# A change to a kernel

A Trainium2 kernel in raw Bass for eight cores. Each change is traced through the code before it is run; then its result is given, and at the end why.

## The inputs

From the reference program:

~~~python
kernel_name = 'mk_prb_d1_jaxref_2048_e792ce'
def setup_inputs(seed: int = 0):
    np.random.seed(seed)
    _w = jnp.asarray
    def _L0_attn_setup():
        import jax, jax.numpy as jnp
        import numpy as np
        BSZ, T, D, N, R = (2, 2048, 2048, 16, 128)
        key = jax.random.key(seed)
        ks = jax.random.split(key, 5)
        x = jax.random.normal(ks[0], (BSZ, T, D), dtype=jnp.float32)
        W_xproj = jax.random.normal(ks[1], (R + 2 * N, D), dtype=jnp.float32) * 0.02
        W_dt = jax.random.normal(ks[2], (D, R), dtype=jnp.float32) * 0.02
        b_dt = jnp.exp(jax.random.uniform(ks[3], (D,), minval=np.log(0.001), maxval=np.log(0.1)).astype(jnp.float32))
        A_log = jax.random.normal(ks[4], (D, N), dtype=jnp.float32) * 0.01
        D_param = jnp.ones((D,), dtype=jnp.float32)
        return {'x': x, 'W_xproj': W_xproj, 'W_dt': W_dt, 'b_dt': b_dt, 'A_log': A_log, 'D_param': D_param}
    _L0_attn_in = _L0_attn_setup()
    def _L0_ffn_setup():
        import jax, jax.numpy as jnp
        import numpy as np
        @jax.custom_vjp
        def ste_sign(x):
            return jnp.sign(x)
        def _ste_fwd(x):
            return (jnp.sign(x), None)
        def _ste_bwd(_, g):
            return (g,)
        ste_sign.defvjp(_ste_fwd, _ste_bwd)
        D_MODEL = 2048
        D_HIDDEN = 8192
        key = jax.random.key(seed)
        k_x, k_up, k_dn = jax.random.split(key, 3)
        x = jax.random.normal(k_x, (2, 2048, D_MODEL), dtype=jnp.float32)
        up_weight = jax.random.normal(k_up, (D_HIDDEN, D_MODEL), dtype=jnp.float32) * 0.02
        down_weight = jax.random.normal(k_dn, (D_MODEL, D_HIDDEN), dtype=jnp.float32) * 0.02
        up_scale = jnp.ones((D_HIDDEN,), dtype=jnp.float32)
        down_scale = jnp.ones((D_MODEL,), dtype=jnp.float32)
        output_scale = jnp.ones((1,), dtype=jnp.float32)
        return {'x': x, 'up_weight': up_weight, 'down_weight': down_weight, 'up_scale': up_scale, 'down_scale': down_scale, 'output_scale': output_scale}
    _L0_ffn_in = _L0_ffn_setup()
    _d = {
        "L0_attn_x": _L0_attn_in["x"],
        "L0_attn_W_xproj": _L0_attn_in["W_xproj"],
        "L0_attn_W_dt": _L0_attn_in["W_dt"],
        "L0_attn_b_dt": _L0_attn_in["b_dt"],
        "L0_attn_A_log": _L0_attn_in["A_log"],
        "L0_attn_D_param": _L0_attn_in["D_param"],
        "L0_ffn_up_weight": _L0_ffn_in["up_weight"],
        "L0_ffn_down_weight": _L0_ffn_in["down_weight"],
        "L0_ffn_up_scale": _L0_ffn_in["up_scale"],
        "L0_ffn_down_scale": _L0_ffn_in["down_scale"],
        "L0_ffn_output_scale": _L0_ffn_in["output_scale"],
    }
    _x0 = _d["L0_attn_x"]
    _d["L0_attn_x"] = jax.random.normal(jax.random.fold_in(jax.random.key(seed), 1), (16, 2048, 2048), dtype=_x0.dtype)
    del _x0
    return _d
~~~

## The kernel

This version passes the check below.

~~~python
import numpy as np
import ml_dtypes
from contextlib import ExitStack
import concourse.bass as bass
import concourse.mybir as mybir
from concourse.bass_utils import run_bass_kernel_spmd
F32 = mybir.dt.float32
BF16 = mybir.dt.bfloat16
AF = mybir.ActivationFunctionType
ALU = mybir.AluOpType
AX = mybir.AxisListType
B_CORE = 2
T = 2048
D = 2048
N = 16
HID = 8192
TT = 512
NT = (B_CORE * T) // TT
SEQ = T // TT
NDC = D // 128
NJ = HID // 128
UPT = NJ + 64
STEPS = NT * NDC
NPOS = STEPS * N
NU = NT * UPT
LA = 3
LB = 4
NWR = 3
NLD = 3
P0 = 6
class Sem:
    def __init__(self, stack, nc, name):
        self.h = stack.enter_context(nc.semaphore(name))
        self.name = name
        self.n = 0
def build_nc():
    nc = bass.Bass("TRN2", target_bir_lowering=False)
    def dram(name, shape, dt, kind):
        return nc.dram_tensor(name, shape, dt, kind=kind).ap()
    x_d = dram("x", [B_CORE * T, D], F32, "ExternalInput")
    wx_d = dram("wx", [128, NDC * 160], F32, "ExternalInput")
    wdt_d = dram("wdt", [128, D], F32, "ExternalInput")
    alog_d = dram("alog", [128, NDC * N], F32, "ExternalInput")
    bdt_d = dram("bdt", [128, NDC], F32, "ExternalInput")
    dpar_d = dram("dpar", [128, NDC], F32, "ExternalInput")
    usc_d = dram("usc", [128, NJ], F32, "ExternalInput")
    dsc_d = dram("dsc", [128, NDC], F32, "ExternalInput")
    osc_d = dram("osc", [128, 1], F32, "ExternalInput")
    w_d = dram("w", [UPT, 128, 2048], F32, "ExternalInput")
    idf_d = dram("identf", [128, 128], F32, "ExternalInput")
    idb_d = dram("identb", [128, 128], BF16, "ExternalInput")
    cv_d = dram("cvals", [128, 3], F32, "ExternalInput")
    out_d = dram("out", [B_CORE * T, D], F32, "ExternalOutput")
    scr_w = dram("scr_w", [UPT, 128, 2048], BF16, "Internal")
    scr_x = dram("scr_x", [NT, NDC, 128, TT], BF16, "Internal")
    scr_bc = dram("scr_bc", [NT, 32 * TT], BF16, "Internal")
    scr_z = dram("scr_z", [B_CORE * T, D], F32, "Internal")
    stk = ExitStack()
    def sb(name, shape, dt):
        return stk.enter_context(nc.sbuf_tensor(name, shape, dt))
    def pst(name, shape, dt):
        return stk.enter_context(nc.psum_tensor(name, shape, dt))
    with stk:
        xn = sb("xn", [128, NDC * TT], BF16)
        bct = sb("bct", [128, 32 * TT], BF16)
        hid = sb("hid", [128, NJ * TT], BF16)
        h_t = sb("h", [128, 4 * TT], F32)
        acc = sb("acc", [128, 2 * 4 * TT], F32)
        Bu = sb("Bu", [128, LB * TT], F32)
        delta = sb("delta", [128, 2 * TT], F32)
        u_t = sb("u", [128, TT], F32)
        xc = sb("xc", [128, 2 * TT], BF16)
        ld = sb("ld", [128, NLD * 1024], F32)
        xnt = sb("xnt", [128, 2 * 512], BF16)
        dx = sb("dx", [128, TT], F32)
        xz = sb("xz", [128, 2 * TT], F32)
        zf = sb("zf", [128, 2 * TT], F32)
        f_t = sb("f", [128, TT], F32)
        wr = sb("wr", [128, NWR * 2048], BF16)
        wx_sb = sb("wx_sb", [128, NDC * 160], BF16)
        wdt_sb = sb("wdt_sb", [128, D], BF16)
        negA = sb("negA", [128, NDC * N], F32)
        st = sb("st", [128, NDC * N], F32)
        dr = sb("dr", [128, 2 * TT], BF16)
        bc = sb("bc", [32, TT], BF16)
        bdt_sb = sb("bdt_sb", [128, NDC], F32)
        dpar_sb = sb("dpar_sb", [128, NDC], F32)
        usc_sb = sb("usc_sb", [128, NJ], F32)
        dsos = sb("dsos", [128, NDC], F32)
        osc_sb = sb("osc_sb", [128, 1], F32)
        cv_sb = sb("cv_sb", [128, 3], F32)
        idf = sb("idf", [128, 128], F32)
        idb = sb("idb", [128, 128], BF16)
        ln = sb("ln", [128, 64], F32)
        ps_dA = pst("ps_dA", [128, LA * 512], F32)
        ps_f = pst("ps_f", [128, 2 * 512], F32)
        ps_m = pst("ps_m", [128, 512], F32)
        ps_z = pst("ps_z", [128, 512], F32)
        ps_o = pst("ps_o", [128, 512], F32)
        ps_tr = ps_m[:, 0:256].bitcast(BF16)
        def sem(name):
            return Sem(stk, nc, name)
        s_cst = sem("s_cst")
        s_pe, s_act, s_dve, s_pool = sem("s_pe"), sem("s_act"), sem("s_dve"), sem("s_pool")
        s_ld = [sem(f"s_ld{i}") for i in range(NLD)]
        s_wr = [sem(f"s_wr{i}") for i in range(NWR)]
        s_ws = [sem(f"s_ws{i}") for i in range(NWR)]
        s_xs, s_bs = sem("s_xs"), sem("s_bs")
        s_xc = [sem("s_xc0"), sem("s_xc1")]
        s_bct = [sem(f"s_bct{i}") for i in range(4)]
        s_xz = [sem("s_xz0"), sem("s_xz1")]
        s_zs = [sem("s_zs0"), sem("s_zs1")]
        s_zf = [sem("s_zf0"), sem("s_zf1")]
        s_os = [sem("s_os0"), sem("s_os1")]
        PE, ACT, DVE, POOL, SP = nc.tensor, nc.scalar, nc.vector, nc.gpsimd, nc.sync
        held = {}
        def need(eng, *tokens):
            for t in tokens:
                if t is None:
                    continue
                s, v = t
                key = (id(eng), s.name)
                if held.get(key, 0) < v:
                    eng.wait_ge(s.h, v)
                    held[key] = v
        def done(instr, s, k=1):
            instr.then_inc(s.h, k)
            s.n += k
            return (s, s.n)
        def dma(to, of, s):
            return done(SP.dma_start(to, of), s, 16)
        tk = {}
        def past(name, i):
            return tk[name, i] if i >= 0 else None
        tk["wx0"] = dma(ld[:, 0:2048], wx_d[:, 0:2048], s_cst)
        dma(ld[:, 2048:2560], wx_d[:, 2048:2560], s_cst)
        dma(negA[:, :], alog_d[:, :], s_cst)
        dma(bdt_sb[:, :], bdt_d[:, :], s_cst)
        dma(dpar_sb[:, :], dpar_d[:, :], s_cst)
        dma(usc_sb[:, :], usc_d[:, :], s_cst)
        dma(dsos[:, :], dsc_d[:, :], s_cst)
        dma(osc_sb[:, :], osc_d[:, :], s_cst)
        dma(cv_sb[:, :], cv_d[:, :], s_cst)
        dma(idf[:, :], idf_d[:, :], s_cst)
        tk["cst"] = dma(idb[:, :], idb_d[:, :], s_cst)
        ACT.add_instruction(mybir.InstLoadActFuncSet(
            name=nc.get_next_instruction_name(), act_func_set_id=6, ins=[], outs=[]))
        need(ACT, tk["cst"])
        tk["wx"] = done(ACT.copy(wx_sb[:, :], ld[:, 0:2560]), s_act)
        need(SP, tk["wx"])
        tk["wdt_ld"] = dma(ld[:, 0:2048], wdt_d[:, :], s_cst)
        t = done(ACT.activation(negA[:, :], negA[:, :], AF.Exp), s_act)
        need(ACT, t)
        done(ACT.mul(negA[:, :], negA[:, :], cv_sb[:, 2:3]), s_act)
        done(ACT.mul(dsos[:, :], dsos[:, :], osc_sb[:, 0:1]), s_act)
        need(ACT, tk["wdt_ld"])
        tk["wdt"] = done(ACT.copy(wdt_sb[:, :], ld[:, 0:2048]), s_act)
        need(ACT, tk["wdt"])
        hooks = {}
        def at(pos, fn):
            hooks.setdefault(pos, []).append(fn)
        jobs = []
        def job(pos, src, use):
            jobs.append((pos, len(jobs), src, use))
        def set_jobs():
            jobs.sort()
            for i, (pos, _, src, use) in enumerate(jobs):
                slot = i % NLD
                buf = ld[:, slot * 1024:(slot + 1) * 1024]
                def load(i=i, slot=slot, buf=buf, src=src):
                    need(SP, tk["ld_free", i - NLD] if i >= NLD else tk["wdt"])
                    tk["ld", i] = dma(buf, src, s_ld[slot])
                def run(i=i, buf=buf, use=use):
                    need(ACT, tk["ld", i])
                    tk["ld_free", i] = use(buf)
                if i < NLD:
                    at(-1000, load)
                else:
                    at(jobs[i - NLD][0], load)
                at(pos, run)
        def plan_ln(k, base):
            def stat(ts, hf):
                def use(buf):
                    c = ts * 2 + hf
                    need(ACT, past("ln_free", k - 1), tk.get("junk"))
                    t = done(ACT.activation(xnt[:, 0:1024], buf, AF.Square,
                                            accum_out=ln[:, c:c + 1]), s_act)
                    need(ACT, t)
                    tk["junk"] = done(ACT.activation(xnt[:, 0:1024], buf, AF.Copy,
                                                     accum_out=ln[:, 8 + c:9 + c]), s_act)
                    return tk["junk"]
                return use
            for i in range(8):
                ts, hf = i // 2, i % 2
                row = k * TT + ts * 128
                job(base + 84 + 6 * i, x_d[row:row + 128, hf * 1024:(hf + 1) * 1024],
                    stat(ts, hf))
            def chain0():
                need(POOL, tk["junk"])
                a = ln[:, 0:16].rearrange("p (c h) -> p c h", h=2)
                tk["ln_sum"] = done(POOL.tensor_tensor(ln[:, 16:24], a[:, :, 0], a[:, :, 1],
                                                       ALU.add), s_pool)
            def chain1():
                need(ACT, tk["ln_sum"])
                done(ACT.mul(ln[:, 24:28], ln[:, 20:24], -1.0 / D), s_act)
                t = done(ACT.mul(ln[:, 28:32], ln[:, 16:20], 1.0 / D), s_act)
                need(ACT, t)
                tk["ln_m2"] = done(ACT.activation(ln[:, 32:36], ln[:, 24:28], AF.Square), s_act)
            def chain2():
                need(POOL, tk["ln_m2"])
                tk["ln_var"] = done(POOL.tensor_tensor(ln[:, 36:40], ln[:, 28:32], ln[:, 32:36],
                                                       ALU.subtract), s_pool)
            def chain3():
                need(ACT, tk["ln_var"])
                t = done(ACT.activation(ln[:, 40:44], ln[:, 36:40], AF.Ln,
                                        bias=cv_sb[:, 0:1]), s_act)
                need(ACT, t)
                tk["ln_rstd"] = done(ACT.activation(ln[:, 44:48], ln[:, 40:44], AF.Exp,
                                                    scale=cv_sb[:, 1:2]), s_act)
            def chain4():
                need(POOL, tk["ln_rstd"])
                tk["ln_nmr"] = done(POOL.tensor_tensor(ln[:, 48:52], ln[:, 24:28], ln[:, 44:48],
                                                       ALU.mult), s_pool)
            for i, fn in enumerate((chain0, chain1, chain2, chain3, chain4)):
                at(base + 130 + 2 * i, fn)
            spots = [base + 144 + 16 * a + b for a in range(6) for b in (7, 11, 15)]
            def norm(j, buf):
                ts, hf = j // 2, j % 2
                for e in range(2):
                    i = 2 * j + e
                    need(ACT, tk["ln_nmr"], tk["junk"], past("xT", 16 * k + i - 2))
                    tk["xnt", k, i] = done(ACT.activation(
                        xnt[:, e * 512:(e + 1) * 512], buf[:, e * 512:(e + 1) * 512],
                        AF.Identity, scale=ln[:, 44 + ts:45 + ts],
                        bias=ln[:, 48 + ts:49 + ts]), s_act)
                tk["ln_free", k] = tk["xnt", k, 2 * j + 1]
                return tk["xnt", k, 2 * j + 1]
            for j in range(8):
                ts, hf = j // 2, j % 2
                row = k * TT + ts * 128
                job(spots[2 * j] - 2, x_d[row:row + 128, hf * 1024:(hf + 1) * 1024],
                    lambda buf, j=j: norm(j, buf))
            def trans(i):
                need(PE, tk["xnt", k, i], tk.get("m_free"), tk["cst"])
                e = i % 2
                for b in range(4):
                    ins = PE.transpose(ps_tr[:, b * 128:(b + 1) * 128],
                                       xnt[:, e * 512 + b * 128:e * 512 + (b + 1) * 128],
                                       idb[:, :])
                tk["xT", 16 * k + i] = done(ins, s_pe)
            def evict(i):
                ts, g = i // 4, i % 4
                need(ACT, tk["xT", 16 * k + i], past("mm", (k - 1) * UPT + 63),
                     past("xs", k - 1), past("xz_mm", k - 1))
                to = xn[:, :].rearrange("p (c t) -> p c t", c=NDC)[
                    :, g * 4:(g + 1) * 4, ts * 128:(ts + 1) * 128]
                tk["m_free"] = tk["xT_ev", k] = done(
                    ACT.copy(to, ps_tr[:, 0:512].rearrange("p (a b) -> p a b", a=4)), s_act)
            for i in range(16):
                at(spots[i], lambda i=i: trans(i))
                at(spots[i] + 2, lambda i=i: evict(i))
            def xstore():
                need(SP, tk["xT_ev", k])
                tk["xs", k] = dma(scr_x[k].rearrange("c p t -> p c t"),
                                  xn[:, :].rearrange("p (c t) -> p c t", c=NDC), s_xs)
            def proj(lo, hi, to):
                need(PE, tk["xT_ev", k], tk["wx"], tk.get("m_free"))
                for c in range(NDC):
                    ins = PE.matmul(to, wx_sb[:, c * 160 + lo:c * 160 + hi],
                                    xn[:, c * TT:(c + 1) * TT],
                                    start=(c == 0), stop=(c == NDC - 1))
                tk["xz_mm", k] = done(ins, s_pe)
            def get_dr():
                need(ACT, tk["xz_mm", k], past("dmm", 16 * (k - 1) - 1))
                tk["m_free"] = tk["dr", k] = done(
                    ACT.copy(dr[:, (k % 2) * TT:(k % 2 + 1) * TT], ps_m[:, :]), s_act)
            def get_bc():
                need(ACT, tk["xz_mm", k], past("bs", k - 1))
                tk["m_free"] = tk["bc", k] = done(ACT.copy(bc[:, :], ps_m[0:32, :]), s_act)
            def bstore():
                need(SP, tk["bc", k])
                tk["bs", k] = dma(scr_bc[k].rearrange("(r t) -> r t", r=32), bc[:, :], s_bs)
            p = spots[15]
            at(p + 3, xstore)
            at(p + 3, lambda: proj(128, 160, ps_m[0:32, :]))
            at(p + 5, get_bc)
            at(p + 6, bstore)
            at(p + 7, lambda: proj(0, 128, ps_m[:, :]))
            at(p + 9, get_dr)
        def load_bct(k, i):
            if k > 0:
                last = 16 * (16 * k - 1) + (i % 2) * 8 + 7
                need(SP, tk["Bu", last] if i < 2 else tk["w", last])
            need(SP, tk["bs", k])
            tk["bct", k, i] = dma(bct[:, i * 4096:(i + 1) * 4096],
                                  scr_bc[k, i * 4096:(i + 1) * 4096].partition_broadcast(128),
                                  s_bct[i])
        def load_xc(s):
            k, c = divmod(s, NDC)
            need(SP, tk["xs", k], past("dx", s - 2), past("u", s - 2))
            tk["xc", s] = dma(xc[:, (s % 2) * TT:(s % 2 + 1) * TT], scr_x[k, c], s_xc[s % 2])
        def delta_mm(s):
            k, c = divmod(s, NDC)
            need(PE, tk["dr", k], tk["wdt"], tk.get("m_free"))
            tk["dmm", s] = done(PE.matmul(ps_m[:, :], wdt_sb[:, c * 128:(c + 1) * 128],
                                          dr[:, (k % 2) * TT:(k % 2 + 1) * TT],
                                          start=True, stop=True), s_pe)
        def dslot(s):
            return delta[:, (s % 2) * TT:(s % 2 + 1) * TT]
        def softplus(s):
            c = s % NDC
            need(ACT, tk["dmm", s], past("u", s - 2))
            tk["m_free"] = done(ACT.activation(dslot(s), ps_m[:, :], AF.Exp,
                                               bias=bdt_sb[:, c:c + 1]), s_act)
            need(ACT, tk["m_free"])
            tk["delta", s] = done(ACT.activation(dslot(s), dslot(s), AF.Ln, bias=1.0), s_act)
        def get_u(s):
            need(POOL, tk["delta", s], tk["xc", s], past("Bu", N * s - 1))
            tk["u", s] = done(POOL.tensor_tensor(u_t[:, :], dslot(s),
                                                 xc[:, (s % 2) * TT:(s % 2 + 1) * TT],
                                                 ALU.mult), s_pool)
        def get_dx(s):
            c = s % NDC
            need(ACT, tk["xc", s], past("zT", s - 1))
            tk["dx", s] = done(ACT.activation(dx[:, :], xc[:, (s % 2) * TT:(s % 2 + 1) * TT],
                                              AF.Identity, scale=dpar_sb[:, c:c + 1]), s_act)
        def get_dA(g):
            s, n = divmod(g, N)
            col = (s % NDC) * N + n
            need(ACT, tk["delta", s], past("scan", g - LA))
            b = g % LA
            tk["dA", g] = done(ACT.activation(ps_dA[:, b * 512:(b + 1) * 512], dslot(s), AF.Exp,
                                              scale=negA[:, col:col + 1]), s_act)
        def get_Bu(g):
            s, n = divmod(g, N)
            k = s // NDC
            need(POOL, tk["u", s], tk["bct", k, n // 8], past("scan", g - LB))
            b = g % LB
            tk["Bu", g] = done(POOL.tensor_tensor(Bu[:, b * TT:(b + 1) * TT], u_t[:, :],
                                                  bct[:, n * TT:(n + 1) * TT], ALU.mult), s_pool)
        def scan(g):
            s, n = divmod(g, N)
            k, c = divmod(s, NDC)
            col = c * N + n
            need(DVE, tk["dA", g], tk["Bu", g], past("w", g - 4))
            first = 0.0
            if k % SEQ:
                need(DVE, tk["st", g - N * NDC])
                first = st[:, col:col + 1]
            a, b, i = g % LA, g % LB, n % 4
            tk["scan", g] = done(DVE.tensor_tensor_scan(
                h_t[:, i * TT:(i + 1) * TT], ps_dA[:, a * 512:(a + 1) * 512],
                Bu[:, b * TT:(b + 1) * TT], first, ALU.mult, ALU.add), s_dve)
        def after_four(g):
            s, n = divmod(g, N)
            k, c = divmod(s, NDC)
            q = n // 4
            ac = acc[:, (s % 2) * 2048:(s % 2 + 1) * 2048]
            need(DVE, tk["scan", g])
            if k % SEQ != SEQ - 1:
                t = done(DVE.tensor_copy(
                    st[:, c * N + 4 * q:c * N + 4 * q + 4],
                    h_t[:, :].rearrange("p (n t) -> p n t", n=4)[:, :, TT - 1]), s_dve)
                for i in range(4):
                    tk["st", g - 3 + i] = t
                need(DVE, t)
            need(DVE, tk["bct", k, 2 + q // 2], past("zT", s - 2))
            C = bct[:, (16 + 4 * q) * TT:(20 + 4 * q) * TT]
            t = done(DVE.tensor_tensor(ac if q == 0 else h_t[:, :], h_t[:, :], C, ALU.mult),
                     s_dve)
            if q:
                need(DVE, t)
                t = done(DVE.tensor_tensor(ac, ac, h_t[:, :], ALU.add), s_dve)
            for i in range(4):
                tk["w", g - 3 + i] = t
            tk["acc", s] = t
        def load_xz(s):
            k, c = divmod(s, NDC)
            need(SP, past("zs", s - 2))
            tk["xz", s] = dma(
                xz[:, (s % 2) * TT:(s % 2 + 1) * TT].rearrange("p (b c) -> p b c", b=4),
                x_d[k * TT:(k + 1) * TT, c * 128:(c + 1) * 128].rearrange(
                    "(b p) c -> p b c", p=128), s_xz[s % 2])
        def z_trans(s):
            need(PE, tk["acc", s], tk["dx", s], past("z_add", s - 1), tk["cst"])
            ac = acc[:, (s % 2) * 2048:(s % 2 + 1) * 2048]
            src = [dx[:, :]] + [ac[:, i * TT:(i + 1) * TT] for i in range(4)]
            for i, a in enumerate(src):
                for b in range(4):
                    ins = PE.matmul(ps_z[:, b * 128:(b + 1) * 128], a[:, b * 128:(b + 1) * 128],
                                    idf[:, :], start=(i == 0 and b == 0), stop=(i == 4),
                                    is_transpose=True, skip_group_check=True)
            tk["zT", s] = done(ins, s_pe)
        def z_add(s):
            need(DVE, tk["zT", s], tk["xz", s])
            sl = xz[:, (s % 2) * TT:(s % 2 + 1) * TT]
            tk["z_add", s] = done(DVE.tensor_tensor(sl, sl, ps_z[:, :], ALU.add), s_dve)
        def z_store(s):
            k, c = divmod(s, NDC)
            need(SP, tk["z_add", s])
            tk["zs", s] = dma(
                scr_z[k * TT:(k + 1) * TT, c * 128:(c + 1) * 128].rearrange(
                    "(b p) c -> p b c", p=128),
                xz[:, (s % 2) * TT:(s % 2 + 1) * TT].rearrange("p (b c) -> p b c", b=4),
                s_zs[s % 2])
        def unit_pos(m):
            return P0 + 2 * m
        def wslot(m):
            return wr[:, (m % NWR) * 2048:(m % NWR + 1) * 2048]
        def sign_half(m, hf):
            def use(buf):
                need(ACT, past("mm", m - NWR), past("ws", m - NWR))
                tk["sg", m, hf] = done(
                    ACT.sign(wslot(m)[:, hf * 1024:(hf + 1) * 1024], buf), s_act)
                return tk["sg", m, hf]
            return use
        def w_store(m):
            need(SP, tk["sg", m, 0], tk["sg", m, 1])
            tk["ws", m] = dma(scr_w[m], wslot(m), s_ws[m % NWR])
        def w_load(m):
            need(SP, tk["mm", m - NWR], tk["ws", m % UPT])
            if m - NWR < UPT:
                need(SP, tk["ws", m - NWR])
            tk["wl", m] = dma(wslot(m), scr_w[m % UPT], s_wr[m % NWR])
        bank = {"n": 0}
        def unit(m):
            k, j = divmod(m, UPT)
            if k == 0:
                need(PE, tk["sg", m, 0], tk["sg", m, 1])
            else:
                need(PE, tk["wl", m])
            W = wslot(m)
            up = j < NJ
            q = (j - NJ) % 4
            if up or q == 0:
                need(PE, past("ps_free", bank["n"] - 2))
                tk["bank", m] = bank["n"] % 2
                tk["use", m] = bank["n"]
                bank["n"] += 1
            else:
                tk["bank", m] = tk["bank", m - 1]
                tk["use", m] = tk["use", m - 1]
            b = tk["bank", m]
            if up:
                need(PE, tk["xT_ev", k])
            else:
                need(PE, tk["relu", k * UPT + 16 * q + 15])
            for i in range(16):
                rhs = xn if up else hid
                o = (i if up else 16 * q + i) * TT
                ins = PE.matmul(ps_f[:, b * 512:(b + 1) * 512], W[:, i * 128:(i + 1) * 128],
                                rhs[:, o:o + TT], start=(i == 0 and (up or q == 0)),
                                stop=(i == 15 and (up or q == 3)))
            tk["mm", m] = done(ins, s_pe)
        def relu(m):
            j = m % UPT
            b = tk["bank", m]
            need(ACT, tk["mm", m])
            tk["relu", m] = tk["ps_free", tk["use", m]] = done(
                ACT.activation(hid[:, j * TT:(j + 1) * TT], ps_f[:, b * 512:(b + 1) * 512],
                               AF.Relu, scale=usc_sb[:, j:j + 1]), s_act)
        def f_get(m, s):
            c = s % NDC
            b = tk["bank", m]
            need(ACT, tk["mm", m], past("fT", s - 1))
            tk["f", s] = tk["ps_free", tk["use", m]] = done(
                ACT.activation(f_t[:, :], ps_f[:, b * 512:(b + 1) * 512], AF.Identity,
                               scale=dsos[:, c:c + 1]), s_act)
        def f_trans(s):
            need(PE, tk["f", s], past("o_add", s - 1))
            for b in range(4):
                ins = PE.matmul(ps_o[:, b * 128:(b + 1) * 128], f_t[:, b * 128:(b + 1) * 128],
                                idf[:, :], start=True, stop=True, is_transpose=True)
            tk["fT", s] = done(ins, s_pe)
        def load_zf(s):
            k, c = divmod(s, NDC)
            need(SP, tk["zs", s], past("os", s - 2))
            tk["zf", s] = dma(
                zf[:, (s % 2) * TT:(s % 2 + 1) * TT].rearrange("p (b c) -> p b c", b=4),
                scr_z[k * TT:(k + 1) * TT, c * 128:(c + 1) * 128].rearrange(
                    "(b p) c -> p b c", p=128), s_zf[s % 2])
        def o_add(s):
            need(DVE, tk["fT", s], tk["zf", s])
            sl = zf[:, (s % 2) * TT:(s % 2 + 1) * TT]
            tk["o_add", s] = done(DVE.tensor_tensor(sl, sl, ps_o[:, :], ALU.add), s_dve)
        def o_store(s):
            k, c = divmod(s, NDC)
            need(SP, tk["o_add", s])
            tk["os", s] = dma(
                out_d[k * TT:(k + 1) * TT, c * 128:(c + 1) * 128].rearrange(
                    "(b p) c -> p b c", p=128),
                zf[:, (s % 2) * TT:(s % 2 + 1) * TT].rearrange("p (b c) -> p b c", b=4),
                s_os[s % 2])
        for k in range(NT):
            plan_ln(k, 256 * (k - 1))
        for m in range(UPT):
            for hf in range(2):
                job(unit_pos(m) - 1, w_d[m, :, hf * 1024:(hf + 1) * 1024], sign_half(m, hf))
        set_jobs()
        for i in range(4):
            at(-15, lambda i=i: load_bct(0, i))
        for k in range(1, NT):
            e = 256 * k
            at(e - 9 - LB + 0.6, lambda k=k: load_bct(k, 0))
            at(e - 9 + 0.6, lambda k=k: load_bct(k, 2))
            at(e - 1 - LB + 0.6, lambda k=k: load_bct(k, 1))
            at(e - 1 + 0.6, lambda k=k: load_bct(k, 3))
        for s in range(STEPS):
            p = 16 * s
            at(p - 20, lambda s=s: load_xc(s))
            at(p - 14, lambda s=s: delta_mm(s))
            at(p - 11 + 0.5, lambda s=s: softplus(s))
            at(p - LB, lambda s=s: get_u(s))
            at(p + 6.5, lambda s=s: get_dx(s))
            at(p + 10, lambda s=s: load_xz(s))
            at(p + 18, lambda s=s: z_trans(s))
            at(p + 24, lambda s=s: z_add(s))
            at(p + 26, lambda s=s: z_store(s))
        for m in range(NU):
            p = unit_pos(m)
            k, j = divmod(m, UPT)
            if k == 0:
                at(p, lambda m=m: w_store(m))
            else:
                at(p - 2 * NWR + 1, lambda m=m: w_load(m))
            at(p, lambda m=m: unit(m))
            if j < NJ:
                at(p + 3.5, lambda m=m: relu(m))
            elif (j - NJ) % 4 == 3:
                s = k * NDC + (j - NJ) // 4
                at(p + 3.5, lambda m=m, s=s: f_get(m, s))
                at(p + 5, lambda s=s: f_trans(s))
                at(p + 7, lambda s=s: load_zf(s))
                at(p + 12, lambda s=s: o_add(s))
                at(p + 14, lambda s=s: o_store(s))
        for g in range(NPOS):
            at(g + 0.1, lambda g=g: scan(g))
            at(g - LA + 0.2, lambda g=g: get_dA(g))
            at(g - LB + 0.3, lambda g=g: get_Bu(g))
            if g % 4 == 3:
                at(g + 0.4, lambda g=g: after_four(g))
        for p in sorted(hooks):
            for fn in hooks[p]:
                fn()
        for s in s_os:
            SP.wait_ge(s.h, s.n)
    return nc
def _pack_inputs(W_xproj, W_dt, b_dt, A_log, D_param, up_w, dn_w, us, ds, osf):
    f32 = np.float32
    wx = np.ascontiguousarray(
        np.asarray(W_xproj, f32).T.reshape(16, 128, 160)
        .transpose(1, 0, 2).reshape(128, 16 * 160))
    wdt = np.ascontiguousarray(np.asarray(W_dt, f32).T)
    alog = np.ascontiguousarray(
        np.asarray(A_log, f32).reshape(16, 128, 16)
        .transpose(1, 0, 2).reshape(128, 256))
    bdt = np.ascontiguousarray(np.asarray(b_dt, f32).reshape(16, 128).T)
    dpar = np.ascontiguousarray(np.asarray(D_param, f32).reshape(16, 128).T)
    usc = np.ascontiguousarray(np.asarray(us, f32).reshape(64, 128).T)
    dsc = np.ascontiguousarray(np.asarray(ds, f32).reshape(16, 128).T)
    osc = np.ascontiguousarray(
        np.broadcast_to(np.asarray(osf, f32).reshape(1, 1), (128, 1)))
    upw = (np.asarray(up_w, f32).reshape(64, 128, 16, 128)
           .transpose(0, 3, 2, 1).reshape(64, 128, 2048))
    dnw = (np.asarray(dn_w, f32).reshape(16, 128, 4, 16, 128)
           .transpose(0, 2, 4, 3, 1).reshape(64, 128, 2048))
    w = np.ascontiguousarray(np.concatenate([upw, dnw], axis=0))
    identf = np.eye(128, dtype=f32)
    identb = np.eye(128, dtype=ml_dtypes.bfloat16)
    cvals = np.ascontiguousarray(
        np.broadcast_to(np.array([[1e-5, -0.5, -1.0]], f32), (128, 3)))
    return dict(wx=wx, wdt=wdt, alog=alog, bdt=bdt, dpar=dpar, usc=usc,
                dsc=dsc, osc=osc, w=w, identf=identf, identb=identb, cvals=cvals)
def kernel(L0_attn_x, L0_attn_W_xproj, L0_attn_W_dt, L0_attn_b_dt,
           L0_attn_A_log, L0_attn_D_param, L0_ffn_up_weight,
           L0_ffn_down_weight, L0_ffn_up_scale, L0_ffn_down_scale,
           L0_ffn_output_scale):
    shared = _pack_inputs(L0_attn_W_xproj, L0_attn_W_dt, L0_attn_b_dt,
                          L0_attn_A_log, L0_attn_D_param, L0_ffn_up_weight,
                          L0_ffn_down_weight, L0_ffn_up_scale,
                          L0_ffn_down_scale, L0_ffn_output_scale)
    x = np.asarray(L0_attn_x, np.float32)
    nc = build_nc()
    in_maps = []
    for c in range(8):
        im = dict(shared)
        im["x"] = np.ascontiguousarray(x[2 * c:2 * c + 2].reshape(B_CORE * T, D))
        in_maps.append(im)
    res = run_bass_kernel_spmd(nc, in_maps, core_ids=list(range(8)))
    out = np.stack([np.asarray(r["out"], np.float32).reshape(B_CORE, T, D)
                    for r in res.results], axis=0)
    return np.ascontiguousarray(out.reshape(16, T, D))
~~~

## The check

Each version is built for the chip and then run in the instruction-level simulator with its race detector on. The run must end, and the outputs must be finite and agree with the reference within bounds. A version can fail by a data race, a semaphore race, a deadlock, NaN or inf, wrong values, a read of memory that it has not written, or a refusal by the build. The simulator fills memory that was never written with NaN and refuses most reads of bytes that still belong to an earlier tile. The race detector takes semaphore waits and drains, with what follows from them, as order. Queue order serves between TensorE's matmuls and transposes, except in the row-tile case below; on another engine it does not order a compute instruction's write after an earlier compute instruction's read, whatever the distance. It also counts as data races, when nothing orders them, two engines on one PSUM bank and 32-partition quadrant, reads included; two matmuls from different row tiles of one tiling mode into one bank and quadrant; and two Pool instructions in which different Q7 cores both read or both write the same 16 partitions, the cores being counted from each operand's start partition. A wait on an engine's compute instruction covers its earlier compute instructions. Most reads of SBUF or PSUM bytes last written under another tensor's name are refused, padding included.

## Change 1, to the kernel above

~~~diff
--- before.py
+++ after.py
@@ -23,7 +23,7 @@
 STEPS = NT * NDC
 NPOS = STEPS * N
 NU = NT * UPT
-LA = 3
+LA = 4
 LB = 4
 NWR = 3
 NLD = 3
@@ -64,7 +64,7 @@
         xn = sb("xn", [128, NDC * TT], BF16)
         bct = sb("bct", [128, 32 * TT], BF16)
         hid = sb("hid", [128, NJ * TT], BF16)
-        h_t = sb("h", [128, 4 * TT], F32)
+        w_t = sb("w_t", [128, 4 * TT], F32)
         acc = sb("acc", [128, 2 * 4 * TT], F32)
         Bu = sb("Bu", [128, LB * TT], F32)
         delta = sb("delta", [128, 2 * TT], F32)
@@ -92,11 +92,10 @@
         idf = sb("idf", [128, 128], F32)
         idb = sb("idb", [128, 128], BF16)
         ln = sb("ln", [128, 64], F32)
-        ps_dA = pst("ps_dA", [128, LA * 512], F32)
+        ps_h = pst("ps_h", [128, LA * 512], F32)
         ps_f = pst("ps_f", [128, 2 * 512], F32)
         ps_m = pst("ps_m", [128, 512], F32)
         ps_z = pst("ps_z", [128, 512], F32)
-        ps_o = pst("ps_o", [128, 512], F32)
         ps_tr = ps_m[:, 0:256].bitcast(BF16)
         def sem(name):
             return Sem(stk, nc, name)
@@ -327,9 +326,9 @@
         def get_dA(g):
             s, n = divmod(g, N)
             col = (s % NDC) * N + n
-            need(ACT, tk["delta", s], past("scan", g - LA))
+            need(ACT, tk["delta", s], past("w", g - LA), past("st", g - LA))
             b = g % LA
-            tk["dA", g] = done(ACT.activation(ps_dA[:, b * 512:(b + 1) * 512], dslot(s), AF.Exp,
+            tk["dA", g] = done(ACT.activation(ps_h[:, b * 512:(b + 1) * 512], dslot(s), AF.Exp,
                                               scale=negA[:, col:col + 1]), s_act)
         def get_Bu(g):
             s, n = divmod(g, N)
@@ -342,38 +341,44 @@
             s, n = divmod(g, N)
             k, c = divmod(s, NDC)
             col = c * N + n
-            need(DVE, tk["dA", g], tk["Bu", g], past("w", g - 4))
+            need(DVE, tk["dA", g], tk["Bu", g])
             first = 0.0
             if k % SEQ:
                 need(DVE, tk["st", g - N * NDC])
                 first = st[:, col:col + 1]
-            a, b, i = g % LA, g % LB, n % 4
+            a, b = g % LA, g % LB
+            h = ps_h[:, a * 512:(a + 1) * 512]
             tk["scan", g] = done(DVE.tensor_tensor_scan(
-                h_t[:, i * TT:(i + 1) * TT], ps_dA[:, a * 512:(a + 1) * 512],
-                Bu[:, b * TT:(b + 1) * TT], first, ALU.mult, ALU.add), s_dve)
+                h, h, Bu[:, b * TT:(b + 1) * TT], first, ALU.mult, ALU.add), s_dve)
+        def carry(g):
+            s, n = divmod(g, N)
+            k, c = divmod(s, NDC)
+            tk["st", g] = tk["st", g - 1] = None
+            if k % SEQ != SEQ - 1:
+                a = (g - 1) % LA
+                need(ACT, tk["w", g])
+                tk["st", g] = tk["st", g - 1] = done(ACT.copy(
+                    st[:, c * N + n - 1:c * N + n + 1],
+                    ps_h[:, a * 512:(a + 2) * 512].rearrange("p (n t) -> p n t", n=2)[
+                        :, :, TT - 1]), s_act)
+        def after_two(g):
+            s, n = divmod(g, N)
+            k, c = divmod(s, NDC)
+            a = (g - 1) % LA
+            ac = acc[:, (s % 2) * 2048:(s % 2 + 1) * 2048]
+            to = ac if n < 4 else w_t
+            o = (n - 1) % 4 * TT
+            need(DVE, tk["scan", g], tk["bct", k, 2 + n // 8],
+                 past("zT", s - 2) if n < 4 else tk["acc", s])
+            tk["w", g] = tk["w", g - 1] = tk["acc", s] = done(DVE.tensor_tensor(
+                to[:, o:o + 2 * TT], ps_h[:, a * 512:(a + 2) * 512],
+                bct[:, (15 + n) * TT:(17 + n) * TT], ALU.mult), s_dve)
         def after_four(g):
             s, n = divmod(g, N)
-            k, c = divmod(s, NDC)
-            q = n // 4
             ac = acc[:, (s % 2) * 2048:(s % 2 + 1) * 2048]
-            need(DVE, tk["scan", g])
-            if k % SEQ != SEQ - 1:
-                t = done(DVE.tensor_copy(
-                    st[:, c * N + 4 * q:c * N + 4 * q + 4],
-                    h_t[:, :].rearrange("p (n t) -> p n t", n=4)[:, :, TT - 1]), s_dve)
-                for i in range(4):
-                    tk["st", g - 3 + i] = t
-                need(DVE, t)
-            need(DVE, tk["bct", k, 2 + q // 2], past("zT", s - 2))
-            C = bct[:, (16 + 4 * q) * TT:(20 + 4 * q) * TT]
-            t = done(DVE.tensor_tensor(ac if q == 0 else h_t[:, :], h_t[:, :], C, ALU.mult),
-                     s_dve)
-            if q:
-                need(DVE, t)
-                t = done(DVE.tensor_tensor(ac, ac, h_t[:, :], ALU.add), s_dve)
-            for i in range(4):
-                tk["w", g - 3 + i] = t
-            tk["acc", s] = t
+            if n > 4:
+                need(DVE, tk["w", g])
+                tk["acc", s] = done(DVE.tensor_tensor(ac, ac, w_t[:, :], ALU.add), s_dve)
         def load_xz(s):
             k, c = divmod(s, NDC)
             need(SP, past("zs", s - 2))
@@ -382,7 +387,7 @@
                 x_d[k * TT:(k + 1) * TT, c * 128:(c + 1) * 128].rearrange(
                     "(b p) c -> p b c", p=128), s_xz[s % 2])
         def z_trans(s):
-            need(PE, tk["acc", s], tk["dx", s], past("z_add", s - 1), tk["cst"])
+            need(PE, tk["acc", s], tk["dx", s], tk.get("z_free"), tk["cst"])
             ac = acc[:, (s % 2) * 2048:(s % 2 + 1) * 2048]
             src = [dx[:, :]] + [ac[:, i * TT:(i + 1) * TT] for i in range(4)]
             for i, a in enumerate(src):
@@ -394,7 +399,8 @@
         def z_add(s):
             need(DVE, tk["zT", s], tk["xz", s])
             sl = xz[:, (s % 2) * TT:(s % 2 + 1) * TT]
-            tk["z_add", s] = done(DVE.tensor_tensor(sl, sl, ps_z[:, :], ALU.add), s_dve)
+            tk["z_add", s] = tk["z_free"] = done(
+                DVE.tensor_tensor(sl, sl, ps_z[:, :], ALU.add), s_dve)
         def z_store(s):
             k, c = divmod(s, NDC)
             need(SP, tk["z_add", s])
@@ -467,9 +473,9 @@
                 ACT.activation(f_t[:, :], ps_f[:, b * 512:(b + 1) * 512], AF.Identity,
                                scale=dsos[:, c:c + 1]), s_act)
         def f_trans(s):
-            need(PE, tk["f", s], past("o_add", s - 1))
+            need(PE, tk["f", s], tk.get("z_free"))
             for b in range(4):
-                ins = PE.matmul(ps_o[:, b * 128:(b + 1) * 128], f_t[:, b * 128:(b + 1) * 128],
+                ins = PE.matmul(ps_z[:, b * 128:(b + 1) * 128], f_t[:, b * 128:(b + 1) * 128],
                                 idf[:, :], start=True, stop=True, is_transpose=True)
             tk["fT", s] = done(ins, s_pe)
         def load_zf(s):
@@ -482,7 +488,8 @@
         def o_add(s):
             need(DVE, tk["fT", s], tk["zf", s])
             sl = zf[:, (s % 2) * TT:(s % 2 + 1) * TT]
-            tk["o_add", s] = done(DVE.tensor_tensor(sl, sl, ps_o[:, :], ALU.add), s_dve)
+            tk["o_add", s] = tk["z_free"] = done(
+                DVE.tensor_tensor(sl, sl, ps_z[:, :], ALU.add), s_dve)
         def o_store(s):
             k, c = divmod(s, NDC)
             need(SP, tk["o_add", s])
@@ -514,8 +521,8 @@
             at(p + 6.5, lambda s=s: get_dx(s))
             at(p + 10, lambda s=s: load_xz(s))
             at(p + 18, lambda s=s: z_trans(s))
-            at(p + 24, lambda s=s: z_add(s))
-            at(p + 26, lambda s=s: z_store(s))
+            at(p + 20.5, lambda s=s: z_add(s))
+            at(p + 22, lambda s=s: z_store(s))
         for m in range(NU):
             p = unit_pos(m)
             k, j = divmod(m, UPT)
@@ -529,16 +536,20 @@
             elif (j - NJ) % 4 == 3:
                 s = k * NDC + (j - NJ) // 4
                 at(p + 3.5, lambda m=m, s=s: f_get(m, s))
-                at(p + 5, lambda s=s: f_trans(s))
+                at(p + 10, lambda s=s: f_trans(s))
                 at(p + 7, lambda s=s: load_zf(s))
-                at(p + 12, lambda s=s: o_add(s))
+                at(p + 12.5, lambda s=s: o_add(s))
                 at(p + 14, lambda s=s: o_store(s))
         for g in range(NPOS):
             at(g + 0.1, lambda g=g: scan(g))
-            at(g - LA + 0.2, lambda g=g: get_dA(g))
             at(g - LB + 0.3, lambda g=g: get_Bu(g))
+            if g % 2:
+                at(g + 0.4, lambda g=g: after_two(g))
+                at(g + 0.5, lambda g=g: carry(g))
+                at(g - LA + 0.6, lambda g=g: get_dA(g - 1))
+                at(g - LA + 0.6, lambda g=g: get_dA(g))
             if g % 4 == 3:
-                at(g + 0.4, lambda g=g: after_four(g))
+                at(g + 0.5, lambda g=g: after_four(g))
         for p in sorted(hooks):
             for fn in hooks[p]:
                 fn()
~~~

### Trace

1. The hunks, in order.
- `LA` 3 to 4: dA slot count.
- `h_t` becomes `w_t`, same shape.
- `ps_dA` becomes `ps_h` with 4 banks; `ps_o` is removed.
- `get_dA`: waits on `w` and `st` of g-4; writes `ps_h`.
- `scan`: drops the `w` wait; runs in place on a `ps_h` bank.
- New `carry` (ACT copy of the state from PSUM to `st`), new `after_two` (DVE multiply into `acc` or `w_t`), and a shortened `after_four`.
- `z_trans`, `z_add`, `f_trans`, `o_add`: all use `ps_z`, guarded by `tk["z_free"]`.
- Schedule: `z_add` p+20.5, `z_store` p+22, `f_trans` p+10, `o_add` p+12.5; `after_two` at g+0.4, `carry` at g+0.5, `get_dA` in pairs at g-3.4, `after_four` at g+0.5.

2. PSUM space. `ps_h` 4 banks, `ps_f` 2, `ps_m` 1, `ps_z` 1 make 8 banks, the full 16 KiB. SBUF is unchanged because `w_t` has the size of `h_t`.

3. Operand legality. The scan takes one tensor input from PSUM (`h`), `Bu` from SBUF, and writes fp32 to PSUM. `after_two` reads `ps_h[:, a*512:(a+2)*512]`, one PSUM input over two banks, with `bct` from SBUF. The Trainium skill page "PSUM — Partial Sum Buffer" allows one PSUM tensor input per VectorE instruction and 4-byte writes; both hold. For odd g, a = (g-1)%4 is 0 or 2, so the slice ends at bank 2 or 4 and stays inside `ps_h`. The scan's output is exactly its first input, same elements in the same order; on in-place scans the Trainium skill does not say.

4. Token lookups at build. At g=1, `get_dA(0)` and `get_dA(1)` are emitted at -2.4, and `past` returns None. At g=5 they are emitted at 1.6 and ask for `w` 0, 1 (set by `after_two(1)` at 1.4) and `st` 0, 1 (set by `carry(1)` at 1.5). For k%4==3 `st` is None, which `need` skips. `scan(g)` asks for `st` of g-256 only when k%4 is nonzero, so tile k-1 has k%4 other than 3 and a real token. `load_bct(k,2)` at e-8.4 asks for `w` at e-9, set at e-8.6; `load_bct(k,3)` at e-0.4 asks for `w` at e-1, set at e-0.6. `tk["acc", s]` for n=5 exists from n=1. No lookup is missing.

5. Do two engines meet on a `ps_h` bank? Pair (0,1) uses banks 0,1; pair (2,3) banks 2,3; pair (4,5) banks 0,1 again.
- `scan(4)` waits `dA 4`. `get_dA(4)` waited `w 0` (DVE `after_two(1)`, the last DVE read of banks 0,1) and `st 0` (ACT `carry(1)`).
- `carry(1)` waits `tk["w", g]`, so its read follows both scans and `after_two(1)`.
- The next DVE access to banks 0,1 is `scan(4)`, behind `dA 4`, behind `carry(1)`.
- `get_dA(5)` writes bank 1 while `scan(4)` may run on bank 0: different banks.
- At g=4095, k=7: no carry, `dA 4094/4095` wait `w 4090/4091`. `after_two(4095)` waits `scan 4095`, which covers `scan 4094`.
Each bank is handed over by a semaphore.

6. `st`. `carry(g)` on ACT writes columns c*16+n-1 and c*16+n. Earlier readers are `scan(g-1)` and `scan(g)`, which take `first` from there; `w g` follows them through `need(DVE, tk["scan", g])`. Reader `scan(g+256)` waits the carry token. The column taken is TT-1 of each bank after the scan, and `after_two` does not overwrite PSUM, so the state is right.

7. `acc` and `w_t`, step s, n odd.
- n=1: o=0, `ac[0:1024]`, `bct` columns 16..18, states 0 and 1. n=3: o=1024, columns 18..20. Both wait `zT s-2`, the last reader of that half.
- n=5: o=0 into `w_t`; n=7: o=1024, waiting `acc s` = `w` at n=5. `after_four` at n=7 waits `w g` and adds.
- n=9 writes `w_t[0:1024]` and waits `tk["acc", s]`, which is the add at n=7 that read it. n=13 likewise after n=11.
- Across steps: `after_two` n=5 of step s+1 waits `acc s+1` (n=3), a later DVE instruction than the n=15 add of step s, and a wait covers earlier ones.
- `bct` token: n=7 reads columns 22..24, quarter 2 (2+0); n=9 reads 24..26, quarter 3 (2+1). The reload of quarter 2 waits `w` at n=7 of the last step, quarter 3 at n=15.
- `z_trans(s)` at 16s+18 takes `acc s` from the add at 16s+15.5.
All 16 states are summed once, in order.

8. The shared bank `ps_z`. `z_trans(s)` sits at 16s+18, 2 mod 16; `z_add` at 4.5 mod 16. For the FFN, j=67+4c, m=128k+67+4c, p=6+2m=256k+140+8c. `f_trans` is at 256k+150+8c, 6 or 14 mod 16; `o_add` at 8.5 or 16.5 mod 16. One period: zT 2, z_add 4.5, fT 6, o_add 8.5, fT 14, o_add 16.5, zT 18. Every PE write is emitted after the DVE reader of the previous content, and `tk.get("z_free")` is that reader's token. For k=0, c=0: fT 150 waits `z_add(8)` at 148.5; c=15: fT 270, o_add 272.5, then `z_trans(16)` at 274 waits it. After the last `z_add(127)` at 2052.5, fT at 2054 and 2062 chain on z_add and o_add. The strict alternation closes the collision question.

9. Accumulation bits in `ps_z`. `z_trans` starts with `start=(i == 0 and b == 0)`. By the same PSUM page that first matmul clears the bits of the whole bank on all four quadrants, so b=1..3 overwrite what `f_trans` left, and i=1..4 add. `f_trans` has `start=True` on each block and overwrites. Each of its matmuls also has `stop=True`, so it leaves no group open for `z_trans`.

10. Moved hooks and deadlock.
- `f_get(s+1)` at p+11.5 of s asks `fT s`, emitted at p+10: present. `f_t` is rewritten only after that read.
- `load_zf(s)` at p+7 needs `zs s` (256k+16c+22; for c=15, 262 against 267) and `os s-2` at p-2. Present.
- `load_xz(s)` at 16s+10 needs `zs s-2` at 16s-10. `get_dx(s)` at 16s+6.5 needs `zT s-1` at 16s+2.
- `softplus(s)` at 16s-10.5 rewrites the delta slot of s-2. Its readers `get_dA` of step s-2 end at 16s-20.4 on ACT. `get_dA(16(s-1))` onward waits `w` tokens, whose chain runs through scans that waited those dA tokens: `get_dA(16s-13)` at 16s-16.4 waits `w 16s-17`, after `scan(16s-17)`, after `dA 16s-17`, the last reader. Ordered.
- `get_dA(16s)` at 16s-2.4 finds `delta s` set.
- Every wait names a token already emitted, so following emission order no cycle can form.

11. Removed waits. `past("w", g - 4)` in `scan` guarded `h_t`, now replaced by the `dA` chain of step 5. `past("z_add", s - 1)` and `past("o_add", s - 1)` are covered by `z_free`, always a DVE token at least as late. Semaphores are only incremented by one engine each, with no new DMA semaphore.

12. Weighing. No unordered access, missing token or index error was found. The riskiest new accesses are the PE writes into the shared `ps_z`, closed by `tk.get("z_free")` with the alternation of step 8, and ACT's `carry` read of `ps_h`, closed by `need(ACT, tk["w", g])` and `past("st", g - LA)`. The residual doubt is the in-place PSUM scan at build. The version is expected to pass.

Verdict before the run: it passes the check (chance of passing: 80 in 100).

### Result

The version passed the check. It also gave the right result on a Trainium2 chip.

## Why change 1 passed

A near version failed with a data race:

~~~text
PsumBankConflict: PSUM bank conflict (core 0): DVE READ(ps_h) and the earlier Activation READ(ps_h) both use PSUM bank 0, partitions 0-31, and nothing orders them: the earlier instruction is Activation instruction #67 and engine DVE is only synchronized with Activation instructions through #64.
Prior Instruction I-381 : ACT TensorCopy out=[dt.float32@st_set:[[256, 128], [1, 2]]] in=[dt.float32@ps_h_set+511:[[2048, 128], [512, 2]]]  update:S[s_act]++1
Current Instruction I-386 : DVE TensorTensor out=[dt.float32@acc_set:[[4096, 128], [1, 1024]]] in=[dt.float32@ps_h_set:[[2048, 128], [1, 1024]], dt.bfloat16@bct_set+8192:[[16384, 128], [1, 1024]]] op=AluOpType.mult  update:S[s_dve]++1
~~~

From that version to this one:

~~~diff
--- before.py
+++ after.py
@@ -357,5 +357,5 @@
             if k % SEQ != SEQ - 1:
                 a = (g - 1) % LA
-                need(ACT, tk["scan", g])
+                need(ACT, tk["w", g])
                 tk["st", g] = tk["st", g - 1] = done(ACT.copy(
                     st[:, c * N + n - 1:c * N + n + 1],
@@ -545,6 +545,6 @@
             at(g - LB + 0.3, lambda g=g: get_Bu(g))
             if g % 2:
-                at(g + 0.2, lambda g=g: carry(g))
                 at(g + 0.4, lambda g=g: after_two(g))
+                at(g + 0.5, lambda g=g: carry(g))
                 at(g - LA + 0.6, lambda g=g: get_dA(g - 1))
                 at(g - LA + 0.6, lambda g=g: get_dA(g))
~~~

The change puts the scan state in `ps_h`, so two engines now read the same banks after each pair of scans where `k % SEQ != SEQ - 1`: DVE in `after_two` and ACT in `carry`. Both read `ps_h[:, a * 512:(a + 2) * 512]`. The deciding rule is in the Trainium skill page "PSUM — Partial Sum Buffer": two engines on one bank and quadrant at once collide, reads against reads included. The message applies the same rule.

The near version had `need(ACT, tk["scan", g])` in `carry`. Both readers then waited on the scan, neither waited on the other, and nothing ordered them. The message names that pair on bank 0: I-381, the ACT copy into `st` from `ps_h_set+511`, and I-386, the DVE multiply into `acc` with `bct_set+8192`. That offset is 16 × 512, so n=1.

The passing version has `need(ACT, tk["w", g])`, which makes the copy wait for the multiply. The hook moves from `g + 0.2` to `g + 0.5` because the token is set only at `g + 0.4`. The next DVE access to those banks waits on `dA`, which waits on `past("st", g - LA)`.

In the original kernel both readers were on DVE and read `h_t` in SBUF, so no bank was shared. This version also gave the right result on the chip.

The trace in hindsight. Step 5 decided it: it found that `carry(1)` waits on `tk["w", g]` and that `past("st", g - LA)` guards the refill, and step 12 named both lines. Step 5 is false in one place: it writes "At g=4095, k=7", but `NPOS` is 128 × 16 = 2048, so the last position is g=2047, where `dA 2046/2047` wait `w 2042/2043`; its conclusion there still holds. On a recount of step 10, 16s-20.4 is the position for g=16s-17, and `get_dA(16s-13)` at 16s-16.4 waits `w 16s-17`. Step 3 left the in-place PSUM scan open; the build, the simulator and the chip run accepted it here.

To carry over. When a change moves data into PSUM and gives it readers on two engines in one bank and quadrant, check that one reader is ordered after the other, by a wait on its token or by what follows from other waits and drains; a shared wait on the producer alone leaves read against read there unordered.
